# Equivariant graph message passing with node update, neighbour sums and layer norm

A Trainium2 kernel in raw Bass, and a series of changes to it. Each change is traced through the code, then its result is given.

Edges are worked in pairs of 128-edge tiles. `GP = 3` pairs make a group, and `PAIRS` is 3·`LG` + 1: ACT takes the last group's sums in trip `GP * LG` and the PE starts no count past group `LG - 1`, so the last group holds four pairs (eight tiles). In each trip DVE's `messages` multiplies gathered rows by filters that the PE's `basis` leaves in PSUM, `add_up` sums the products by receiver in banks 4 and 5, and once a group ACT copies the finished sums out with `take_sums` and `take_total`. Beside this, DVE's `sender_hots` fills `src_hot`, ACT's `key_hots` fills `key_hot`, the PE's `count` multiplies the two into `bank[6]`, and DVE's `add_counts` adds that into `counts`. The first `EARLY_BLOCKS` blocks of 128 nodes are updated within the same trips, and `ending` updates the rest, multiplies the counts by the updated rows and normalises. Each engine runs its own stream, and semaphores such as `basis_made`, `summed`, `counted` and `counts_taken` order them.

## The inputs

The reference program's inputs, by name, type and shape:

~~~text
x: float32 [1250, 512]
src: int32 [40000]
dst: int32 [40000]
edge_attr_3: float32 [40000, 3]
edge_weight: float32 [40000]
L0_gnn_W1: float32 [128, 128]
L0_gnn_b1: float32 [128]
L0_gnn_W2: float32 [20, 384]
L0_gnn_b2: float32 [384]
L0_gnn_W3: float32 [128, 384]
L0_gnn_b3: float32 [384]
L0_gnn_U: float32 [128, 128]
L0_gnn_V: float32 [128, 128]
L0_gnn_Wu1: float32 [256, 128]
L0_gnn_bu1: float32 [128]
L0_gnn_Wu2: float32 [128, 384]
L0_gnn_bu2: float32 [384]
~~~

## The kernel

This version passes the check below. Parts that the changes do not touch are left out, as marked.

~~~python
from contextlib import ExitStack
import concourse.bass as bass
from concourse import mybir
import numpy as np
F32 = mybir.dt.float32
F32R = mybir.dt.float32r
BF16 = mybir.dt.bfloat16
I32 = mybir.dt.int32
U16 = mybir.dt.uint16
F16 = mybir.dt.float16
ALU = mybir.AluOpType
ACT = mybir.ActivationFunctionType
AX = mybir.AxisListType
P = 128
R_CUT = 1.4415
N_RBF = 20
EPS = 1e-5
MAGIC = 1.5 * 2.0 ** 23
TWO_PI = float(np.nextafter(np.float32(2 * np.pi), np.float32(0)))
TJ = 4
GE = TJ * P
SPAN = 32
GROUP = 6
WIDE = 8
SLOT_PAIRS = 8
STAGES = 4
KEY_STEP = 4096
QUAD = 4
PIECE_PAIRS = 20
CELL = 84
WINDOW = 64
STACK_BUFS = 4
EARLY_BLOCKS = 8
MARGIN = 500
SCRATCH = 20736
SIDE = 9328
HIGH_AT = 256
REST_AT = 1280
STAT_AT = 2560
FILTER_BANKS = 3
TABLES = 6
WORK_TABLES = 4
def build(nc, x, src, dst, ea, ew, W1, b1, W2, b2, W3, b3, U, V, Wu1, bu1, Wu2, bu2, out):
    N, D = x.shape
    E = src.shape[0]
    C = W1.shape[0]
    C3 = 3 * C
    TW = C3 + 2 * C
    NW = -(-N // P)
    NFULL = N // P
    NTAIL = N - NFULL * P
    NT = -(-E // P)
    NGF = E // GE
    ETAIL = E - NGF * GE
    GR = 81
    NPAD = NW * P
    THIRDS = ((0, 512), (512, 1024), (1024, NPAD))
    WINDOWS = ((0, 4), (4, 8), (8, NW))
    PAIRS = -(-NT // 2)
    QUADS = -(-PAIRS // 2)
    PIECES = -(-PAIRS // PIECE_PAIRS)
    PIECE_TILES = 2 * PIECE_PAIRS
    PIECE_QUADS = PIECE_TILES // QUAD
    GP = GROUP // 2
    NG = -(-PAIRS // GP)
    LG = PAIRS // GP
    NCOL = GR * TJ
    LAST_BASE = N
    TCOL = N + SPAN
    EXTRA = -(-N // SPAN)
    TABLE_STEPS = 10
    FIRST_SPLITS = 2
    FAR = 2.0 ** 20
    KEYS = NW * SPAN
    ZB = 21
    SUM_ROWS = P * ZB * 256 // C
    THIRD = -(-NPAD // 3)
    SUMMED_BY = [-(-((w + 1) * P * E // N + MARGIN) // (GROUP * P)) for w in range(EARLY_BLOCKS)]
    FIRST_SLOT = [GP * n + 8 + (GP * n) % 2 for n in SUMMED_BY]
    assert all(b - a >= 14 for a, b in zip(FIRST_SLOT, FIRST_SLOT[1:])) and FIRST_SLOT[-1] + 14 < PAIRS
    assert NG * GROUP <= NCOL and 4 * (LAST_BASE + SPAN) <= SUM_ROWS and 4 * NPAD <= SUM_ROWS and TCOL % 2 == 0
    assert C == P and PIECES * PIECE_TILES <= NCOL and CELL == 4 * N_RBF + 4 and N_RBF + WINDOW == CELL
    node_table = nc.dram_tensor("node_table", (NPAD, TW), F32, kind="Internal").ap()
    sum_rows = nc.dram_tensor("sum_rows", (SUM_ROWS, C), F32, kind="Internal").ap()
    sum_nodes = sum_rows.rearrange("(n k) c -> n k c", k=4)
    with ExitStack() as ctx:
        def sb(name, shape, dt=F32):
            return ctx.enter_context(nc.sbuf_tensor(name, shape, dt))
        def sem(name):
            return ctx.enter_context(nc.semaphore(name))
        psum = ctx.enter_context(nc.psum_tensor("psum", [P, 8, 512], F32))
        bank = [psum[:, i, :] for i in range(8)]
        class Region:
            def __init__(self, ap, width):
                self.ap, self.width, self.at = ap, width, 0
# ... lines 96 to 103 left out
        def next_at():
            return -(-nc.sbuf_base // 32) * 32
# ... lines 106 to 110 left out
        def rounded(name, shape, at):
            return nc.alloc_sbuf_tensor_at(name, [P] + shape, F32R, offset=at)
        def regions():
            return (Region(scratch, SCRATCH), Region(work, NW * D + 2 * TJ * TW), Region(side, SIDE))
# ... lines 115 to 183 left out
        STARTS = r_rad.at
# ... lines 185 to 217 left out
        LOOP_AT = max(STARTS, NW * D)
# ... lines 219 to 242 left out
        S = {n: sem(n) for n in names}
# ... lines 244 to 246 left out
        B = {n: sem(n) for n in block_names}
# ... lines 248 to 251 left out
        L = {n: sem(n) for n in loop_names}
        gathered = [sem(f"gathered{s}") for s in range(SLOT_PAIRS)]
        EARLY_BANKS = (7, 0, 1, 2, 3, 6)
        LATE_BANKS = (4, 5, 7, 0)
        EARLY = len(EARLY_BANKS)
        def out_bank(d):
            return EARLY_BANKS[d] if d < EARLY else LATE_BANKS[d - EARLY]
        def block_bank(w):
            return bank[7] if w < EARLY_BLOCKS else bank[4 + w - EARLY_BLOCKS]
        def kept(bufs, w):
            return bufs[int(w == EARLY_BLOCKS)]
        def before(w):
            return {0: None, EARLY_BLOCKS: None, EARLY_BLOCKS + 1: EARLY_BLOCKS - 1}.get(w, w - 1)
        def at_slots(offset):
            return {f + offset: w for w, f in enumerate(FIRST_SLOT)}
        def high_part(w):
            return update_high[:, w + 7 if w < EARLY_BLOCKS else w - EARLY_BLOCKS, :]
        def group_of(pair):
            return min(pair // GP, LG - 1)
        def pairs_by(n):
            return PAIRS if n == LG - 1 else GP * (n + 1)
        def through(n, b, of=2):
            return (n + of - 1 - b) // of
        def filter_bank(w):
            return bank[5 + w % FILTER_BANKS]
        def piece_slots(k):
            first = [s for s in range(PIECE_PAIRS) if s % 2 == 0]
            return {(first if p == 1 else [s for s in range(PIECE_PAIRS * (p - 1) - 5, PAIRS) if s % GP == 0])[k]: p
                    for p in range(1, PIECES)}
        def after(slots):
            return {s + 1: p for s, p in slots.items()}
        def piece_cells(p, k, n=1):
            return cells[:, p % 2, :, k * N_RBF:(k + n) * N_RBF]
        def high_half(p, k):
            halves = cells[:, p % 2].bitcast(BF16).rearrange("p t (e h) -> p t e h", h=2)
            return halves[:, :, k * N_RBF:(k + 1) * N_RBF, 1]
        def passes_needed(eng):
            eng.wait_ge(S["ranges_set"], 1)
            return eng.value_load(rounds[0:1, 0:1], min_val=0, max_val=1)
        def next_pass(eng, r):
            eng.sem_inc(S["pass_done"], 1)
            eng.wait_ge(S["pass_go"], r + 1)
            eng.sem_inc(S["pass_begun"], 1)
        def again(eng):
            eng.wait_ge(B["update_made"], 2 * EARLY_BLOCKS)
            eng.sem_inc(S["again_ready"], 1)
            eng.wait_ge(S["again_go"], 1)
            eng.sem_inc(S["again_begun"], 1)
        block = ctx.enter_context(nc.Block())
        @block.sync
        def _(sp):
# ... lines 303 to 306 left out
            def on_rows(b_, rows_):
                return b_.rearrange("(a f) -> a f", a=1).to_broadcast((rows_, C3))
# ... lines 309 to 332 left out
            def block_sums(w):
                return sum_nodes[w * P:(w + 1) * P, :, :].rearrange("p k c -> p (k c)")
            def read_sums(w):
                if w >= 2:
                    sp.wait_ge(B["x1_made"], 2 * (w - 2) + 2)
                sp.dma_start(x1[:, w, :], block_sums(w)).then_inc(sums_in[w % 2], 16)
            def store_sums(first):
                for n in range(LG):
                    into = nodes_of(n)
# ... lines 342 to 360 left out
            with sp.If(more == 1):
                with sp.Fori(0, EXTRA) as r:
# ... lines 363 to 367 left out
                    sp.wait_ge(L["products_made"], 2 * PAIRS)
                    sp.wait_ge(L["basis_made"], PAIRS)
                    sp.wait_ge(L["src_hot_made"], LG)
                    sp.wait_ge(L["key_off_made"], 2 * PAIRS)
                    sp.wait_ge(L["key_hot_made"], PAIRS)
                    sp.wait_ge(L["hot_made"], 2 * LG)
                    sp.wait_ge(L["counted"], LG)
# ... lines 375 to 525 left out
        def _(act):
# ... lines 527 to 553 left out
            def sine(p):
                act.wait_ge(L["turn_made"], p + 1)
                a.activation(piece_cells(p, 1), piece_cells(p, 1), ACT.Sin, scale=TWO_PI).then_inc(L["sin_made"], 1)
            def copy_wave(p):
                act.wait_ge(L["wave_made"], p + 1)
                if p >= 2:
                    act.wait_ge(L["stack_turned"], PIECE_QUADS * (p - 1))
                a.copy(piece_cells(p, 3), piece_cells(p, 1)).then_inc(L["wave_copied"], 1)
            def take_stack(q):
                act.wait_ge(L["stack_turned"], q + 1)
                if q >= STACK_BUFS:
                    act.wait_ge(L["basis_made"], 2 * (q - STACK_BUFS) + 2)
                a.copy(stacks[:, q % STACK_BUFS].rearrange("p t e -> p (t e)"), bank[7]).then_inc(L["stack_taken"], 1)
            words, spans = NW * TCOL // 2, 5
# ... lines 568 to 598 left out
            act.wait_ge(S["tables_made"], 5)
            def key_offsets(i):
                b = i % 2
                if i >= 2:
                    act.wait_ge(L["key_hot_made"], i - 1)
                for j in range(2):
                    t = 2 * i + j
                    a.activation(key_off[:, b, j, :], key_no[:, :], ACT.Abs, bias=less_key[:, t:t + 1]
                                 ).then_inc(L["key_off_made"], 1)
            def key_hots(i):
                n, b = group_of(i), i % 2
                t = 2 * (i - GP * n)
                act.wait_ge(L["key_off_made"], 2 * i + 2)
                if n >= 2:
                    act.wait_ge(L["counted"], n - 1)
                a.activation(key_hot[:, n % 2, t:t + 2, :], key_off[:, b, :, :], ACT.Relu, bias=one_f[:, :], scale=-1.0
                             ).then_inc(L["key_hot_made"], 1)
            def take_sums(n):
                act.wait_ge(L["summed"], pairs_by(n))
                a.copy(total[:, :], bank[4 + n % 2]).then_inc(L["copied"], 1)
            def take_total(n):
                act.wait_ge(L["combined"], n + 1)
                if n >= STAGES:
                    act.wait_ge(L["stored"], 64 * (n - STAGES + 1))
                a.copy(stage[:, n % STAGES, :], bank[4 + n % 2][:, 0:C]).then_inc(L["sums_taken"], 1)
            sine_at, copy_at = after(piece_slots(2)), after(piece_slots(3))
            def take_x1T(w):
                act.wait_ge(B["x1T_turned"], w + 1)
                if before(w) is not None:
                    act.wait_ge(B["z1_made"], before(w) + 1)
                    act.wait_ge(B["update_made"], 2 * before(w) + 2)
                a.copy(kept(x1T, w), block_bank(w)).then_inc(B["x1T_taken"], 1)
            def take_u(w):
                act.wait_ge(B["u_made"], w + 1)
                if before(w) is not None:
                    act.wait_ge(B["update_made"], 2 * before(w) + 2)
                a.copy(kept(vu, w), block_bank(w)[:, 0:C3]).then_inc(B["u_taken"], 1)
            def take_v(w):
# ... lines 637 to 640 left out
            def root(w):
                act.wait_ge(B["norm_turned"], w + 1)
                if before(w) is not None:
                    act.wait_ge(B["z1_made"], before(w) + 1)
                a.activation(kept(nT, w), block_bank(w)[:, 0:C], ACT.Sqrt, bias=least_square[:, :]).then_inc(B["norm_made"], 1)
            def silu(w):
                act.wait_ge(B["z1_made"], w + 1)
                if before(w) is not None:
                    act.wait_ge(B["gate_made"], before(w) + 1)
                a.activation(kept(h1T, w), block_bank(w)[:, 0:C], ACT.Silu, bias=bu1c[:, :]).then_inc(B["h1_made"], 1)
            def take_gates(w):
                act.wait_ge(B["gate_made"], w + 1)
                a.copy(kept(x1T, w)[:, C:C3].rearrange("p (b c) -> p b c", b=2),
                       block_bank(w)[:, 0:C3].rearrange("p (b c) -> p b c", b=3)[:, 0:3:2, :]).then_inc(B["gate_taken"], 1)
            block_steps = [(take_x1T, at_slots(2)), (take_u, at_slots(4)), (take_v, at_slots(6)), (root, at_slots(8)),
                           (silu, at_slots(10)), (take_gates, at_slots(12))]
            def high(w):
                act.wait_ge(B["update_made"], 2 * w + 2)
                a.copy(high_part(w), x1[:, w, :]).then_inc(S["update_hi"], 1)
            def key_pass(first):
                if not first:
                    sine(0)
                    copy_wave(0)
                for q in range(3):
                    take_stack(q)
                for i in range(GP):
                    key_offsets(i)
                    if i:
                        key_hots(i - 1)
                for i in range(PAIRS):
                    if i + GP < PAIRS:
                        key_offsets(i + GP)
                    if i + GP - 1 < PAIRS:
                        key_hots(i + GP - 1)
                    if i % 2 and (i + 5) // 2 < QUADS:
                        take_stack((i + 5) // 2)
                    if first:
                        for step, slots in block_steps:
                            if i in slots:
                                step(slots[i])
                    if i >= GP and i % GP == 0:
                        take_sums(i // GP - 1)
                    if i >= GP + 2 and (i - GP - 2) % GP == 0:
                        take_total((i - GP - 2) // GP)
                    if i in sine_at:
                        sine(sine_at[i])
                    if i in copy_at:
                        copy_wave(copy_at[i])
                behind = (PAIRS - GP - 2) // GP + 1
                for n in range(PAIRS // GP, LG):
                    if n - behind >= 1:
                        take_total(behind)
                        behind += 1
                    take_sums(n)
                if first:
                    for w in range(FIRST_SPLITS):
                        high(w)
                for n in range(behind, LG):
                    take_total(n)
            act.wait_ge(S["ld_weights"], 48)
            more = passes_needed(act)
            key_pass(True)
            def ending(again):
                act.wait_ge(L["summed"], PAIRS)
                act.wait_ge(L["counts_taken"], LG)
                act.wait_ge(L["copied"], LG)
                act.wait_ge(L["basis_made"], PAIRS)
                act.wait_ge(L["stack_turned"], QUADS)
                def split_counts(w):
                    a.activation(counts_r[:, w, :], counts[:, w, 0:NPAD], ACT.Relu, accum_out=degrees[:, w:w + 1]
                                 ).then_inc(S["counts_split"], 1)
                split_counts(0)
                for w in range(0 if again else FIRST_SPLITS, FIRST_SPLITS):
                    high(w)
                for w in range(FIRST_SPLITS, EARLY_BLOCKS):
                    if w % 2 == 0:
                        split_counts(w // 2)
                    high(w)
                split_counts(4)
                for k, (step, _) in enumerate(block_steps):
                    for w in range(EARLY_BLOCKS, NW):
                        step(w)
                    if k < 5:
                        split_counts(5 + k)
                act.wait_ge(S["counts_split"], NW)
                a.activation(flags, degrees, ACT.Relu, bias=most_exact[:, :]).then_inc(S["flags_made"], 1)
                for w in range(EARLY_BLOCKS, NW):
                    high(w)
                def deviation(w):
                    act.wait_ge(S["ln_mean"], w + 1)
                    a.activation(stat[:, w, 9:10], stat[:, w, 7:8], ACT.Sqrt, bias=eps_c[:, :]).then_inc(S["std_made"], 1)
                def scaled_rows(w):
                    act.wait_ge(S["ln_shift"], w + 1)
                    a.activation(xw[:, w, :], xw[:, w, :], ACT.Identity, bias=stat[:, w, 11:12], scale=stat[:, w, 10:11]
                                 ).then_inc(S["y_made"], 1)
                for w in range(NW):
                    deviation(w)
                    if w:
                        scaled_rows(w - 1)
                scaled_rows(NW - 1)
            with act.If(more == 0):
                ending(0)
            with act.Else():
                with act.Fori(0, EXTRA) as r:
                    act.wait_ge(L["counts_taken"], LG)
                    act.wait_ge(L["combined"], LG)
                    a.copy(total[:, :], zeros_bf[:, 0:1].to_broadcast((P, 4 * C))).then_inc(S["carry_zeroed"], 1)
                    next_pass(act, r)
                    key_pass(False)
                again(act)
                for w in range(EARLY_BLOCKS):
                    for step, _ in block_steps:
                        step(w)
                ending(FIRST_SPLITS)
        @block.vector
        def _(dve):
            v = nc.vector
            steps = [0]
            def then(ins):
                steps[0] += 1
                ins.then_inc(S["dve_step"], 1)
                dve.wait_ge(S["dve_step"], steps[0])
# ... lines 763 to 772 left out
            def columns(ap):
                return ap.rearrange("p (g j) -> p j g", j=TJ)
            def turned(i, rows_=P):
                return bank[i][0:rows_, 0:NCOL].rearrange("p (j g) -> p j g", j=TJ)
            def by_group(ap):
                return ap[:, 0:NG * GROUP].rearrange("p (n i) -> p n i", i=GROUP)
# ... lines 779 to 798 left out
            def angles(p):
                if p >= 2:
                    dve.wait_ge(L["stack_turned"], PIECE_QUADS * (p - 1))
                    dve.wait_ge(L["wave_copied"], p - 1)
                v.tensor_tensor(piece_cells(p, 1), per_edge(r_c, p),
# ... lines 804 to 817 left out
            def less_high(p):
                dve.wait_ge(L["wave_made"], p + 1)
                v.tensor_tensor(piece_cells(p, 2), piece_cells(p, 1), high_half(p, 1), ALU.subtract
                                ).then_inc(L["less_high_made"], 1)
            def low_part(p):
                dve.wait_ge(L["less_high_made"], p + 1)
                v.tensor_tensor(piece_cells(p, 0), piece_cells(p, 2), high_half(p, 2), ALU.subtract
                                ).then_inc(L["low_made"], 1)
            dve.wait_ge(S["edges_float"], 2)
            then(v.tensor_copy(dst_hi_f, dst_hi_i))
            v.tensor_reduce(most[:, :], dst_f.rearrange("g (j f) -> g j f", j=TJ), AX.X, ALU.max).then_inc(S["span_made"], 1)
            v.tensor_reduce(least[:, :], dst_hi_f.rearrange("g (j f) -> g j f", j=TJ), AX.X, ALU.min).then_inc(S["span_made"], 1)
            table_vec(0)
# ... lines 831 to 883 left out
            def edge_tables(step, n):
# ... lines 885 to 889 left out
                v.scalar_tensor_tensor(out=less_key[:, 0:NG * GROUP], in0=sh_c[:, 0:NG * GROUP], scalar=-float(KEY_STEP),
                                       in1=rel_c[:, 0:NG * GROUP], op0=ALU.mult, op1=ALU.subtract).then_inc(step, 1)
                v.tensor_tensor(shift, lane_diff[:, :].unsqueeze(1).to_broadcast((P, NG, SPAN)),
                                step_b[:, :].unsqueeze(2).to_broadcast((P, NG, SPAN)), ALU.is_equal).then_inc(step, 1)
# ... lines 894 to 899 left out
            def tiles_of(n):
                return slice(GROUP * n, 2 * pairs_by(n))
            def receiver_hots(n):
                t, b = tiles_of(n), n % 2
                T = t.stop - t.start
                if n >= 2:
                    dve.wait_ge(L["summed"], pairs_by(n - 2))
                v.tensor_tensor(hot[:, b, 0:T, 0, :], node_no[:, 0:SPAN].unsqueeze(1).to_broadcast((P, T, SPAN)),
                                rel_c[:, t].unsqueeze(2).to_broadcast((P, T, SPAN)), ALU.is_equal).then_inc(L["hot_made"], 1)
                dve.wait_ge(L["hot_made"], 2 * n + 1)
                v.tensor_tensor(hot[:, b, 0:T, 1:4, :], hot[:, b, 0:T, 0:1, :].to_broadcast((P, T, 3, SPAN)),
                                ea_c[:, :, t].rearrange("p k j -> p j k").unsqueeze(3).to_broadcast((P, T, 3, SPAN)),
                                ALU.mult).then_inc(L["hot_made"], 1)
            def sender_hots(n):
                t, b = tiles_of(n), n % 2
                T = t.stop - t.start
                if n >= 2:
                    dve.wait_ge(L["counted"], n - 1)
                v.tensor_tensor(src_hot[:, b, :, 0:T], node_wide[:, :, 0:T],
                                slow_c[:, t].unsqueeze(1).to_broadcast((P, P, T)), ALU.is_equal).then_inc(L["src_hot_made"], 1)
            def messages(i, rows_in):
                s, q = i % SLOT_PAIRS, slice(2 * (i % 2), 2 * (i % 2) + 2)
                if rows_in is None:
                    dve.wait_ge(gathered[s], 32 * (i // SLOT_PAIRS + 1))
                else:
                    dve.reg_add(rows_in[s], rows_in[s], 32)
                    dve.wait_ge(gathered[s], dve.snap(rows_in[s]))
                dve.wait_ge(L["basis_made"], i + 1)
                v.tensor_tensor(rows[s][:, :, C3:TW], rows[s][:, :, C3:TW], psum[:, q, C:C3], ALU.mult
                                ).then_inc(L["products_made"], 1)
                vec = rows[s][:, :, 0:C3].rearrange("p j (k c) -> p j k c", k=3)
                v.tensor_tensor(vec, vec, psum[:, q, 0:C].unsqueeze(2).to_broadcast((P, 2, 3, C)), ALU.mult
                                ).then_inc(L["products_made"], 1)
            base_reg = dve.alloc_register("first_node_of_group")
            def add_counts(n):
                dve.reg_load(base_reg, base_i[0:1, n:n + 1])
                at = dve.snap(base_reg, min_val=0, max_val=LAST_BASE)
                dve.wait_ge(L["counted"], n + 1)
                if n:
                    dve.wait_ge(L["counts_taken"], n)
                into = counts[:, :, bass.ds(at, SPAN)]
                v.tensor_tensor(into, into, bank[6][:, 0:KEYS].rearrange("p (s d) -> p s d", s=NW), ALU.add
                                ).then_inc(L["counts_taken"], 1)
            def new_x1(w):
                dve.wait_ge(sums_in[w % 2], 16 * (w // 2 + 1))
                if before(w) is not None:
                    dve.wait_ge(B["dot_made"], before(w) + 1)
                    dve.wait_ge(B["x1T_turned"], before(w) + 1)
                new = kept(x1_new, w)
                v.tensor_tensor(new[:, 0:C3].rearrange("p (c k) -> p k c", k=3),
# ... lines 950 to 964 left out
            def update(w):
                dot, first, third = (kept(x1T, w)[:, k * C:(k + 1) * C] for k in range(3))
                dve.wait_ge(B["gate_taken"], w + 1)
                dve.wait_ge(B["dot_made"], w + 1)
                v.tensor_tensor(dot, dot, first, ALU.mult).then_inc(B["dot_scaled"], 1)
                dve.wait_ge(B["x1_made"], 2 * w + 2)
                v.tensor_tensor(x1[:, w, 0:C3].rearrange("p (c k) -> p c k", k=3),
                                kept(vu, w).rearrange("p (c k) -> p c k", k=3),
                                first.unsqueeze(2).to_broadcast((P, C, 3)), ALU.mult).then_inc(B["update_made"], 1)
                dve.wait_ge(B["dot_scaled"], w + 1)
                v.tensor_tensor(x1[:, w, C3:D], dot, third, ALU.add).then_inc(B["update_made"], 1)
            block_steps = [(new_x1, at_slots(0)), (residual, at_slots(1)), (products, at_slots(9)), (dots, at_slots(10)), (update, at_slots(13))]
            steps_at = [(angles, piece_slots(0)), (near, piece_slots(1)), (remainder, piece_slots(2)),
                        (scaled, piece_slots(3)), (less_high, piece_slots(4)), (low_part, piece_slots(5))]
            def message_pass(rows_in=None):
                if rows_in is not None:
                    angles(0)
                    near(0)
                    remainder(0)
                scaled(0)
                less_high(0)
                low_part(0)
                receiver_hots(0)
                sender_hots(0)
                for i in range(PAIRS):
                    messages(i, rows_in)
                    n = i // GP
                    if i % GP == 1 and n >= 1:
                        add_counts(n - 1)
                    if i % GP == 1 and n + 1 < LG:
                        sender_hots(n + 1)
                    if i % GP == 2 and n + 1 < LG:
                        receiver_hots(n + 1)
                    for step, slots in steps_at:
                        if i in slots:
                            step(slots[i])
                    if rows_in is None:
                        for step, slots in reversed(block_steps):
                            if i in slots:
                                step(slots[i])
                for n in range((PAIRS - 2) // GP, LG):
                    add_counts(n)
            more = passes_needed(dve)
            dve.wait_ge(S["uv_made"], 1)
            v.tensor_copy(u_uv[:, 1, :], bank[3][:, 0:C]).then_inc(S["uv_set"], 1)
            dve.wait_ge(S["counts_zeroed"], 5)
            dve.wait_ge(S["uv_set"], 1)
            message_pass()
            rows_in = [dve.alloc_register(f"rows_in_slot{s}") for s in range(SLOT_PAIRS)]
            for s, reg in enumerate(rows_in):
                dve.reg_mov(reg, 32 * through(PAIRS, s, SLOT_PAIRS))
            def ending():
                dve.wait_ge(L["basis_made"], PAIRS)
                dve.wait_ge(L["counts_taken"], LG)
                dve.wait_ge(L["stack_turned"], QUADS)
                dve.wait_ge(L["summed"], PAIRS)
                def both(step):
                    for w in range(EARLY_BLOCKS, NW):
                        step(w)
                both(new_x1)
                both(residual)
                both(products)
                both(dots)
                both(update)
                dve.wait_ge(S["flags_summed"], 1)
                then(v.tensor_reduce(many_f, bank[5][0:1, 0:NW], AX.X, ALU.max))
                v.tensor_scalar(many, many_f, 0.5, None, ALU.is_gt).then_inc(S["many_set"], 1)
                dve.wait_ge(S["many_set"], 1)
                many_edges = dve.value_load(many[0:1, 0:1], min_val=0, max_val=1)
                dve.wait_ge(S["counts_split"], NW)
                def rest_of(d):
                    v.tensor_tensor(rest[:, :, :], counts[:, :, d * P:(d + 1) * P],
                                    counts_r[:, :, d * P:(d + 1) * P].bitcast(F32), ALU.subtract).then_inc(S["rest_made"], 1)
                def scale(w):
                    dve.wait_ge(S["std_made"], w + 1)
                    v.reciprocal(stat[:, w, 10:11], stat[:, w, 9:10]).then_inc(S["ln_scale"], 1)
                def offset(w):
                    dve.wait_ge(S["ln_scale"], w + 1)
                    v.scalar_tensor_tensor(out=stat[:, w, 11:12], in0=stat[:, w, 6:7], scalar=-1.0, in1=stat[:, w, 10:11],
                                           op0=ALU.mult, op1=ALU.mult).then_inc(S["ln_shift"], 1)
                def layer_norm(with_rest):
                    if with_rest:
                        rest_of(0)
                    for w in range(NW):
                        res, st = xw[:, w, :], stat[:, w, :]
                        dve.wait_ge(S["window_done"], w + 1)
                        dve.wait_ge(B["residual_made"], w + 1)
                        v.tensor_tensor(res, res, bank[out_bank(w)], ALU.add).then_inc(S["res_made"], 1)
                        if with_rest and w + 1 < NW:
                            rest_of(w + 1)
                        if w:
                            scale(w - 1)
                        dve.wait_ge(S["res_made"], w + 1)
                        v.bn_stats(st[:, 0:6], res).then_inc(S["ln_stats"], 1)
                        if w:
                            offset(w - 1)
                        dve.wait_ge(S["ln_stats"], w + 1)
                        v.bn_aggr(st[:, 6:8], st[:, 0:6]).then_inc(S["ln_mean"], 1)
                    scale(NW - 1)
                    offset(NW - 1)
                with dve.If(many_edges == 0):
                    layer_norm(False)
                with dve.Else():
                    layer_norm(True)
# ... lines 1069 to 1071 left out
            with dve.Else():
                with dve.Fori(0, EXTRA) as r:
                    dve.wait_ge(L["key_off_made"], 2 * PAIRS)
                    dve.wait_ge(L["sums_taken"], LG)
                    dve.wait_ge(L["summed"], PAIRS)
                    dve.wait_ge(S["bases_read"], r + 1)
                    dve.sem_inc(S["pass_seen"], 1)
# ... lines 1079 to 1101 left out
        def _(pe):
# ... lines 1103 to 1118 left out
            def filter_of(w):
                pe.wait_ge(S["h_made"], min(3, max(w, w // 4) + 1))
                if w >= FILTER_BANKS:
                    pe.wait_ge(S["table_vec_made"], w - FILTER_BANKS + 1)
# ... lines 1123 to 1131 left out
            for i, a in enumerate((dst_f, src_f, ea_k[:, :, 0], ea_k[:, :, 1], ea_k[:, :, 2])):
                for j in range(TJ):
                    last = turn_(bank[i][:, j * GR:(j + 1) * GR], a[:, j * P:(j + 1) * P], ident[0:GR, 0:GR])
                last.then_inc(S["edges_turned"], 1)
            for w in range(2, 4):
                filter_of(w)
            pe.wait_ge(S["span_made"], 2)
            pe.wait_ge(S["edges_taken"], 3)
            for i, a in enumerate((least, most)):
                for j in range(TJ):
                    last = turn_(bank[i][0:1, j * GR:(j + 1) * GR], a[:, j:j + 1], ident[0:GR, 0:GR])
            last.then_inc(S["span_turned"], 1)
            for w in range(4, 7):
                filter_of(w)
# ... lines 1146 to 1158 left out
            def turn_stack(q, read_first=None):
                if q % PIECE_QUADS == 0:
                    pe.wait_ge(L["low_made"], q // PIECE_QUADS + 1)
                    pe.wait_ge(L["wave_copied"], q // PIECE_QUADS + 1)
                if q:
                    pe.wait_ge(L["stack_taken"], q)
                if read_first is not None:
                    k, w = read_first
                    for name, n in taken_by[k]:
                        pe.wait_ge(B[name], n * (w + 1))
                for j in range(QUAD):
                    for h in range(2):
                        last = mm(bank[7][h * WINDOW:(h + 1) * WINDOW, j * P:(j + 1) * P], window(QUAD * q + j, h),
                                  ident_bf[:, :], start=True, stop=True)
                last.then_inc(L["stack_turned"], 1)
            def basis(i):
                pe.wait_ge(L["stack_taken"], i // 2 + 1)
                for j in range(2):
                    last = mm(bank[2 * (i % 2) + j][:, 0:C3], stacks[:, (i // 2) % STACK_BUFS, 2 * (i % 2) + j, :], w2s[:, :],
                              start=True, stop=True)
                last.then_inc(L["basis_made"], 1)
            def count(n, tiles):
                if tiles.start == 0:
                    pe.wait_ge(L["src_hot_made"], n + 1)
                    if n:
                        pe.wait_ge(L["counts_taken"], n)
                pe.wait_ge(L["key_hot_made"], GP * n + tiles.stop // 2)
                for t in tiles:
                    last = mm(bank[6][:, 0:KEYS], src_hot[:, n % 2, :, t], key_hot[:, n % 2, t, :],
                              start=t == 0, stop=True, skip_group_check=True)
                if tiles.stop == 2 * pairs_by(n) - GROUP * n:
                    last.then_inc(L["counted"], 1)
            def carry(n):
                if n:
                    pe.wait_ge(L["copied"], n)
                for k, part in enumerate((2, 3, 0, 1)):
                    mm(bank[4 + n % 2][part * SPAN:(part + 1) * SPAN, k * C:(k + 1) * C], shift[:, n, :],
                       total[:, k * C:(k + 1) * C], start=False, stop=True, skip_group_check=True)
            def add_up(i):
                n, b, s = group_of(i), 4 + group_of(i) % 2, i % SLOT_PAIRS
                first, t = i == GP * n, 2 * (i - GP * n)
                pe.wait_ge(L["hot_made"], 2 * n + 2)
                if first and n >= 2:
                    pe.wait_ge(L["sums_taken"], n - 1)
                for j in range(2):
                    mm(bank[b][j * SPAN:(j + 1) * SPAN, :], hot[:, n % 2, t + j, 0, :], rows[s][:, j, 0:4 * C],
                       start=first, stop=True, skip_group_check=True)
                if i == GP * n + 1:
                    carry(n)
                for k in range(3):
                    for j in range(2):
                        last = mm(bank[b][(2 + j) * SPAN:(3 + j) * SPAN, k * C:(k + 1) * C], hot[:, n % 2, t + j, 1 + k, :],
                                  rows[s][:, j, 4 * C:5 * C], start=first and k == 0, stop=True, skip_group_check=True)
                last.then_inc(L["summed"], 1)
            def combine(n):
                pe.wait_ge(L["copied"], n + 1)
                for k in range(4):
                    last = mm(bank[4 + n % 2][k * SPAN:(k + 1) * SPAN, 0:C], stack[:, :], total[:, k * C:(k + 1) * C],
                              start=True, stop=True, skip_group_check=True)
                last.then_inc(L["combined"], 1)
            def turn_x1(w):
                pe.wait_ge(B["x1_made"], 2 * w + 2)
                for i in range(4):
                    last = turn_(block_bank(w)[:, i * P:(i + 1) * P], kept(x1_new, w)[:, i * P:(i + 1) * P], ident[:, :])
                last.then_inc(B["x1T_turned"], 1)
            def vectors(w, h, done):
                for i in range(3):
                    last = mm(block_bank(w)[:, i * C:(i + 1) * C], kept(x1T, w)[:, i * C:(i + 1) * C], u_uv[:, h, :],
                              start=True, stop=True)
                last.then_inc(done, 1)
            def make_u(w):
                pe.wait_ge(B["x1T_taken"], w + 1)
                vectors(w, 0, B["u_made"])
            def make_v(w):
                pe.wait_ge(B["u_taken"], w + 1)
                vectors(w, 1, B["v_made"])
            def turn_norms(w):
# ... lines 1236 to 1238 left out
                for k in range(3):
                    last = mm(block_bank(w)[:, 0:C], squares[:, k, :], ident[:, :], start=k == 0, stop=k == 2)
                last.then_inc(B["norm_turned"], 1)
            def middle(w):
                pe.wait_ge(B["norm_made"], w + 1)
# ... lines 1244 to 1254 left out
            def sum_pass(first):
                for b in range(4, 6):
                    mm(bank[b], zeros_bf[:, 0:P], zeros_bf[:, :], start=True, stop=True)
                turn_stack(0)
                turn_stack(1)
                turn_stack(2)
                basis(0)
                basis(1)
                for i in range(PAIRS):
                    pe.wait_ge(L["products_made"], 2 * i + 2)
                    if i + 2 < PAIRS:
                        basis(i + 2)
                    add_up(i)
                    if i >= GP and i == GP * group_of(i) + 1:
                        combine(group_of(i) - 1)
                    if i % GP == 1:
                        count(i // GP, range(0, 2))
                    if i % GP == 2:
                        count(i // GP, range(2, 2 * pairs_by(i // GP) - GROUP * (i // GP)))
                    if i % 2 == 0 and i // 2 + 3 < QUADS:
                        turn_stack(i // 2 + 3, step_at.get(i - 1) if first else None)
                    if first and i in step_at:
                        k, w = step_at[i]
                        pe.wait_ge(L["stack_taken"], min(i // 2 + 4, QUADS))
                        block_steps[k](w)
                combine(LG - 1)
            pe.wait_ge(S["table_vec_made"], NW)
            pe.wait_ge(S["base_taken"], 1)
            pe.wait_ge(S["carry_zeroed"], 1)
            pe.wait_ge(S["uv_set"], 1)
            pe.wait_ge(S["cells_set"], 1)
            pe.wait_ge(S["ld_weights"], 48)
            pe.wait_ge(S["bias_made"], 2)
            more = passes_needed(pe)
            sum_pass(True)
            def ending(again):
                pe.wait_ge(L["counts_taken"], LG)
                pe.wait_ge(L["products_made"], 2 * PAIRS)
                pe.wait_ge(L["stack_taken"], QUADS)
                pe.wait_ge(B["update_made"], 2 * EARLY_BLOCKS)
                def second_messages(d, s, counted=None):
                    n = P if s < NFULL else NTAIL
                    edges = (counts_r[:, s, d * P:(d + 1) * P] if counted is None else counted[:, s, :])[0:n]
                    for k, part in enumerate((high_part(s), update_low[:, s, :])):
                        last = mm(bank[out_bank(d)], edges, part[0:n], start=(counted is None and s == 0 and k == 0),
                                  stop=(counted is None and s == NW - 1 and k == 1))
                    return last
                def rest_and_last(d):
                    with pe.If(many_edges == 1):
                        pe.wait_ge(S["rest_made"], d + 1)
                        for s in range(NW):
                            second_messages(d, s, rest)
                    second_messages(d, NW - 1).then_inc(S["window_done"], 1)
                def both(step):
                    for w in range(EARLY_BLOCKS, NW):
                        step(w)
                for s in range(EARLY_BLOCKS):
                    pe.wait_ge(S["counts_split"], s + 1)
                    pe.wait_ge(S["update_split"], again + s + 1)
                    for d in range(EARLY):
                        second_messages(d, s)
                    if s == 1:
                        pe.wait_ge(L["sums_taken"], LG)
                    if 1 <= s <= len(block_steps):
                        both(block_steps[s - 1])
                pe.wait_ge(S["counts_split"], NW)
                pe.wait_ge(B["update_made"], 2 * NW)
                pe.wait_ge(S["flags_made"], 1)
                mm(bank[5][0:1, 0:NW], one_f[:, :], flags, start=True, stop=True).then_inc(S["flags_summed"], 1)
                for s in range(EARLY_BLOCKS):
                    second_messages(EARLY, s)
                pe.wait_ge(S["many_set"], 1)
                many_edges = pe.value_load(many[0:1, 0:1], min_val=0, max_val=1)
                for d in range(NW):
                    if d >= EARLY + 2:
                        pe.wait_ge(S["res_made"], d - EARLY - 1)
                    for s in range(0 if d > EARLY else EARLY_BLOCKS, NW - 1):
                        pe.wait_ge(S["update_split"], again + s + 1)
                        second_messages(d, s)
                    pe.wait_ge(S["update_split"], again + NW)
                    rest_and_last(d)
            with pe.If(more == 0):
                ending(0)
            with pe.Else():
                with pe.Fori(0, EXTRA) as r:
                    pe.wait_ge(L["counts_taken"], LG)
                    pe.wait_ge(L["sums_taken"], LG)
                    pe.wait_ge(L["products_made"], 2 * PAIRS)
                    next_pass(pe, r)
                    sum_pass(False)
                again(pe)
                pe.wait_ge(L["stack_taken"], QUADS)
                for w in range(EARLY_BLOCKS):
                    if w:
# ... lines 1349 to 1352 left out
_INS = ['x', 'src', 'dst', 'edge_attr_3', 'edge_weight', 'L0_gnn_W1', 'L0_gnn_b1', 'L0_gnn_W2', 'L0_gnn_b2',
        'L0_gnn_W3', 'L0_gnn_b3', 'L0_gnn_U', 'L0_gnn_V', 'L0_gnn_Wu1', 'L0_gnn_bu1', 'L0_gnn_Wu2', 'L0_gnn_bu2']
def kernel(**inputs):
# ... lines 1356 to 1359 left out
    for name in _INS:
        a = np.ascontiguousarray(inputs[name])
        arrays[f"in_{name}"] = a
        args.append(nc.dram_tensor(f"in_{name}", a.shape, mybir.dt.from_np(a.dtype), kind="ExternalInput").ap())
    out = nc.dram_tensor("out", inputs["x"].shape, F32, kind="ExternalOutput").ap()
# ... lines 1365 to 1368 left out
~~~

## The check

Each version is built for the chip and then run in the instruction-level simulator with its race detector on. The run must end, and the outputs must be finite and agree with the reference within bounds. A version can fail by a data race (a PSUM bank conflict among them), a semaphore race, a deadlock, NaN or inf, wrong values, a read of memory that it has not written, or a refusal by the build. The simulator fills memory that was never written with NaN and refuses most reads of bytes that still belong to an earlier tile.

## Change 1, to the kernel above

~~~diff
--- before.py
+++ after.py
@@ -989,10 +989,10 @@
                 for i in range(PAIRS):
                     messages(i, rows_in)
                     n = i // GP
-                    if i % GP == 1 and n >= 1:
-                        add_counts(n - 1)
-                    if i % GP == 1 and n + 1 < LG:
-                        sender_hots(n + 1)
+                    if i % GP == 1 and n >= 2:
+                        add_counts(n - 2)
+                    if i % GP == 1 and n < LG:
+                        sender_hots(n)
                     if i % GP == 2 and n + 1 < LG:
                         receiver_hots(n + 1)
                     for step, slots in steps_at:
~~~

In `message_pass`, the loop now calls `add_counts` for group n - 2 instead of n - 1 and `sender_hots` for group n instead of n + 1, while the calls before and after the loop stay. Two things are to be checked: whether `count` gets the `counts_taken` value it awaits before `messages` needs a later `basis_made`, and whether `sender_hots` and `add_counts` each run exactly once per group.

On the PE, `count(1, range(0, 2))` stands in trip i = 4, behind `basis(6)`, and waits for `counts_taken` at 1. The diff puts `add_counts(0)` in DVE trip i = 7, behind `messages(7)`, which waits for `basis_made` at 8. `basis(7)` belongs to PE trip 5, so the two engines would stand still there.

DVE calls `sender_hots(0)` ahead of the loop, and in trip i = 1, with n = 0, `sender_hots(n)` calls it again. Both write `src_hot[:, 0, :, 0:T]`, and the `counted` wait inside applies only for `n >= 2`. Between them lie `messages(0)`, `angles(1)` and `messages(1)`. The messages wait on `gathered` and `basis_made`, and the PE issues `basis(0)` and `basis(1)` before it waits on any `src_hot_made`.

So no wait orders the second write behind the first: a write-after-write race on DVE. Both writes hold the same comparison, so that pair alone spares a chip; the standstill would not. The race comes first, in trip 1. `add_counts` also never gets group `LG - 2`.

Verdict: it fails with a data race.

Result: the version failed with a data race.

~~~text
RaceCondition: Single-core race (core 0)
WRITE(scratch) without proper synchronization with prior op WRITE(scratch) which is DVE instruction #74, but this WRITE is only synchronized with DVE instructions through #72.
Prior Instruction I-8985 : DVE TensorTensor out=[dt.bfloat16@scratch_set+28800:[[41472, 128], [8, 128], [1, 6]]] in=[dt.float16@scratch_set+30848:[[41472, 128], [8, 128], [1, 6]], dt.float16@slow_c_set:[[324, 128], [0, 128], [1, 6]]] op=AluOpType.is_equal  update:S[src_hot_made]++1
Current Instruction I-8995 : DVE TensorTensor out=[dt.bfloat16@scratch_set+28800:[[41472, 128], [8, 128], [1, 6]]] in=[dt.float16@scratch_set+30848:[[41472, 128], [8, 128], [1, 6]], dt.float16@slow_c_set:[[324, 128], [0, 128], [1, 6]]] op=AluOpType.is_equal  update:S[src_hot_made]++1
~~~

## Change 2, to the kernel above

~~~diff
--- before.py
+++ after.py
@@ -663,15 +663,11 @@
                     copy_wave(0)
                 for q in range(3):
                     take_stack(q)
-                for i in range(GP):
-                    key_offsets(i)
+                for i in range(PAIRS + 1):
+                    if i < PAIRS:
+                        key_offsets(i)
                     if i:
                         key_hots(i - 1)
-                for i in range(PAIRS):
-                    if i + GP < PAIRS:
-                        key_offsets(i + GP)
-                    if i + GP - 1 < PAIRS:
-                        key_hots(i + GP - 1)
                     if i % 2 and (i + 5) // 2 < QUADS:
                         take_stack((i + 5) // 2)
                     if first:
@@ -985,14 +981,13 @@
                 less_high(0)
                 low_part(0)
                 receiver_hots(0)
-                sender_hots(0)
                 for i in range(PAIRS):
                     messages(i, rows_in)
                     n = i // GP
-                    if i % GP == 1 and n >= 1:
-                        add_counts(n - 1)
-                    if i % GP == 1 and n + 1 < LG:
-                        sender_hots(n + 1)
+                    if i % GP == 1 and n >= 2:
+                        add_counts(n - 2)
+                    if i % GP == 1 and n < LG:
+                        sender_hots(n)
                     if i % GP == 2 and n + 1 < LG:
                         receiver_hots(n + 1)
                     for step, slots in steps_at:
@@ -1002,7 +997,7 @@
                         for step, slots in reversed(block_steps):
                             if i in slots:
                                 step(slots[i])
-                for n in range((PAIRS - 2) // GP, LG):
+                for n in range((PAIRS - 2) // GP - 1, LG):
                     add_counts(n)
             more = passes_needed(dve)
             dve.wait_ge(S["uv_made"], 1)
@@ -1267,17 +1262,20 @@
                     add_up(i)
                     if i >= GP and i == GP * group_of(i) + 1:
                         combine(group_of(i) - 1)
-                    if i % GP == 1:
-                        count(i // GP, range(0, 2))
-                    if i % GP == 2:
-                        count(i // GP, range(2, 2 * pairs_by(i // GP) - GROUP * (i // GP)))
+                    if i >= GP and i % GP == 1:
+                        count(i // GP - 1, range(0, 2))
+                    if i >= GP and i % GP == 2:
+                        count(i // GP - 1, range(2, GROUP))
                     if i % 2 == 0 and i // 2 + 3 < QUADS:
                         turn_stack(i // 2 + 3, step_at.get(i - 1) if first else None)
                     if first and i in step_at:
                         k, w = step_at[i]
                         pe.wait_ge(L["stack_taken"], min(i // 2 + 4, QUADS))
                         block_steps[k](w)
+                rest_tiles = 2 * PAIRS - GROUP * (LG - 1)
+                count(LG - 1, range(0, rest_tiles - 2))
                 combine(LG - 1)
+                count(LG - 1, range(rest_tiles - 2, rest_tiles))
             pe.wait_ge(S["table_vec_made"], NW)
             pe.wait_ge(S["base_taken"], 1)
             pe.wait_ge(S["carry_zeroed"], 1)
~~~

ACT now makes `key_off` and `key_hot` in step with its main loop rather than `GP` pairs ahead, and `sender_hots`, `count` and `add_counts` each move one group later, with the tails adjusted. Two things are to be checked: whether the closing `count` and `combine` calls agree with ACT's order of `take_sums` and `key_hots`, and whether every group passes through `bank[6]` into `counts` exactly once.

`rest_tiles` is 8. `count(LG - 1, range(0, 6))` waits for `key_hot_made` at 3·`LG` = `PAIRS - 1`. ACT reaches that with `key_hots(PAIRS - 2)` in trip `PAIRS - 1`, ahead of `take_sums(LG - 1)` in the same trip. That `take_sums` waits for `summed` at `PAIRS`, and every `add_up` precedes the closing calls. `copied` then reaches `LG` for `combine(LG - 1)`. ACT trip `PAIRS` issues `key_hots(PAIRS - 1)`, which the final `count` awaits. The two orders agree.

`sender_hots(n)` runs in DVE trip 3n + 1 for n up to `LG - 1`. `count(n)` runs in PE trips 3n + 4 and 3n + 5 up to `LG - 2`, then once after the loop, signalling `counted` only at stop 8. `add_counts` covers 0 to `LG - 3` in the loop and `LG - 2`, `LG - 1` after it.

`count(n)` needs `counts_taken` at n from `add_counts(n - 1)` in DVE trip 3n + 4. That trip needs `basis(3n + 4)` and `counted` at n, both from PE trip 3n + 2. Each group is added once, and no circle forms.

Verdict: it passes the check.

Result: the version passed the check.

## Change 3, on top of change 2

~~~diff
--- before.py
+++ after.py
@@ -997,7 +997,7 @@
                         for step, slots in reversed(block_steps):
                             if i in slots:
                                 step(slots[i])
-                for n in range((PAIRS - 2) // GP - 1, LG):
+                for n in range((PAIRS - 2) // GP, LG):
                     add_counts(n)
             more = passes_needed(dve)
             dve.wait_ge(S["uv_made"], 1)
~~~

The loop of `add_counts` calls that closes `message_pass` now starts one group later, at `(PAIRS - 2) // GP`. Two things are to be checked: whether the calls in the main loop and those after it together cover every group, and whether `counts_taken` can reach the value that `count(LG - 1, ...)` and the last `add_counts` wait for.

In the version it starts from, the DVE loop calls `add_counts(n - 2)` in trips with `i % GP == 1`. The last such trip has n = `LG - 1`, so the loop covers groups 0 to `LG - 3`. `(PAIRS - 2) // GP` is `LG - 1`, so the closing range now holds group `LG - 1` alone. Group `LG - 2` is in neither part, and `counts_taken` stands at `LG - 2` when the loop ends.

After its own loop the PE enters `count(LG - 1, range(0, rest_tiles - 2))`. Its tiles start at 0, so it waits for `counts_taken` at `LG - 1`, one more than it has. DVE meanwhile enters `add_counts(LG - 1)`, whose first wait is for `counted` at `LG`. The groups 0 to `LG - 2` gave `LG - 1` increments. The missing one comes from `count(LG - 1, range(rest_tiles - 2, rest_tiles))`, behind the PE's blocked wait.

The PE waits for an addition from DVE, and DVE waits for a count from the PE. Neither can move: the kernel deadlocks.

Verdict: it deadlocks.

Result: the version deadlocked.

~~~text
DeadlockException: Deadlock detected!
simulate(): machine quiescent with 13 timeline(s) still parked — deadlock:
  Core 0: PE waits for DVE, DVE waits for PE.
  The program has branches, so an instruction said to be still to come may never run.
  Core 0: PE is stuck at I-17741 (EventSemaphore, just before kernel.py:1182): counts_taken (Sem218) is 50 and must be >= 51. DVE I-10669 (TensorTensor, kernel.py:937) would add 1, but comes 2 instructions after I-10668, where DVE is stuck; 51 more instructions would add to it.
  Core 0: DVE is stuck at I-10668 (EventSemaphore, just before kernel.py:937): counted (Sem213) is 51 and must be >= 52. PE I-17755 (Matmult, kernel.py:1182) would add 1, but comes 12 instructions
~~~

## Change 4, to the kernel above

~~~diff
--- before.py
+++ after.py
@@ -663,15 +663,11 @@
                     copy_wave(0)
                 for q in range(3):
                     take_stack(q)
-                for i in range(GP):
-                    key_offsets(i)
+                for i in range(PAIRS + 1):
+                    if i < PAIRS:
+                        key_offsets(i)
                     if i:
                         key_hots(i - 1)
-                for i in range(PAIRS):
-                    if i + GP < PAIRS:
-                        key_offsets(i + GP)
-                    if i + GP - 1 < PAIRS:
-                        key_hots(i + GP - 1)
                     if i % 2 and (i + 5) // 2 < QUADS:
                         take_stack((i + 5) // 2)
                     if first:
@@ -1277,7 +1273,10 @@
                         k, w = step_at[i]
                         pe.wait_ge(L["stack_taken"], min(i // 2 + 4, QUADS))
                         block_steps[k](w)
+                rest_tiles = 2 * PAIRS - GROUP * (LG - 1)
+                count(LG - 1, range(0, rest_tiles - 2))
                 combine(LG - 1)
+                count(LG - 1, range(rest_tiles - 2, rest_tiles))
             pe.wait_ge(S["table_vec_made"], NW)
             pe.wait_ge(S["base_taken"], 1)
             pe.wait_ge(S["carry_zeroed"], 1)
~~~

ACT now makes `key_off` and `key_hot` in step with its main loop rather than `GP` pairs ahead, and `sum_pass` gains two `count(LG - 1, ...)` calls around its last `combine`. Two things are to be checked: whether each group is counted into `bank[6]` and signalled on `counted` once, and whether `key_hots` can supply each `key_hot_made` value that `count` awaits, given where `take_sums` waits on `summed`.

The main loop still calls `count(n, ...)` in PE trips 3n + 1 and 3n + 2 for n from 0 to `LG - 1`. For the last group the second call is `range(2, 8)`, and its stop of 8 signals `counted`. The added closing calls would count group `LG - 1` afresh, from `start=t == 0`, and raise `counted` to `LG` + 1. They stand after the loop.

ACT now makes `key_hots(i - 1)` in trip i. Group n < `LG - 1` needs `key_hot_made` at 3n + 3, which comes in ACT trip 3n + 3 ahead of `take_sums(n)`. The last group's `range(2, 8)` call is in PE trip `PAIRS - 2` and needs `GP * n + 4` = `PAIRS`, so it needs `key_hots(PAIRS - 1)`, which is ACT trip `PAIRS`.

Before that, in trip `PAIRS - 1`, ACT's `take_sums(LG - 1)` waits for `summed` at `PAIRS`. The PE has summed pairs 0 to `PAIRS - 2`, so `summed` is `PAIRS - 1`, and `add_up(PAIRS - 1)` is in its next trip. The PE waits for ACT and ACT for the PE: a deadlock, reached before the duplicate counts.

Verdict: it deadlocks.

Result: the version deadlocked.

~~~text
DeadlockException: Deadlock detected!
simulate(): machine quiescent with 20 timeline(s) still parked — deadlock:
  Core 0: ACT waits for PE, PE waits for ACT.
  The program has branches, so an instruction said to be still to come may never run.
  Core 0: ACT is stuck at I-6970 (TensorCopy, kernel.py:618): summed (Sem214) is 156 and must be >= 157. PE I-17770 (Matmult, kernel.py:1206) would add 1, but c
~~~

## Change 5, to the kernel above

This one passes the check and is taken as given; later changes start from it.

~~~diff
--- before.py
+++ after.py
@@ -69,7 +69,7 @@
     TCOL = N + SPAN
     EXTRA = -(-N // SPAN)
     TABLE_STEPS = 10
-    FIRST_SPLITS = 2
+    FIRST_SPLITS = 8
     FAR = 2.0 ** 20
     KEYS = NW * SPAN
     ZB = 21
@@ -270,6 +270,12 @@
             return min(pair // GP, LG - 1)
         def pairs_by(n):
             return PAIRS if n == LG - 1 else GP * (n + 1)
+        def last_in_slots(w):
+            last = (PAIRS - 1) // SLOT_PAIRS * SLOT_PAIRS
+            ends = HIGH_AT + (w + 8) * D
+            return max(p for p in range(last - SLOT_PAIRS, PAIRS)
+                       if p + SLOT_PAIRS >= PAIRS and p % SLOT_PAIRS >= 2
+                       and (p % SLOT_PAIRS - 2) * 2 * TW < ends and (p % SLOT_PAIRS - 1) * 2 * TW > ends - D)
         def through(n, b, of=2):
             return (n + of - 1 - b) // of
         def filter_bank(w):
@@ -657,6 +663,10 @@
             def high(w):
                 act.wait_ge(B["update_made"], 2 * w + 2)
                 a.copy(high_part(w), x1[:, w, :]).then_inc(S["update_hi"], 1)
+            def early_high(w):
+                act.wait_ge(L["summed"], last_in_slots(w) + 1)
+                act.wait_ge(L["key_hot_made"], PAIRS)
+                high(w)
             def key_pass(first):
                 if not first:
                     sine(0)
@@ -678,45 +688,43 @@
                         for step, slots in block_steps:
                             if i in slots:
                                 step(slots[i])
-                    if i >= GP and i % GP == 0:
+                    if i >= GP and i % GP == 0 and i // GP < LG:
                         take_sums(i // GP - 1)
+                    if first and i == PAIRS - 2:
+                        for w in range(FIRST_SPLITS // 2):
+                            early_high(w)
                     if i >= GP + 2 and (i - GP - 2) % GP == 0:
                         take_total((i - GP - 2) // GP)
                     if i in sine_at:
                         sine(sine_at[i])
                     if i in copy_at:
                         copy_wave(copy_at[i])
-                behind = (PAIRS - GP - 2) // GP + 1
-                for n in range(PAIRS // GP, LG):
-                    if n - behind >= 1:
-                        take_total(behind)
-                        behind += 1
-                    take_sums(n)
                 if first:
-                    for w in range(FIRST_SPLITS):
-                        high(w)
-                for n in range(behind, LG):
-                    take_total(n)
+                    for w in range(FIRST_SPLITS // 2, FIRST_SPLITS):
+                        early_high(w)
+            assert PAIRS // GP == LG and (PAIRS - GP - 2) // GP == LG - 2
+            def last_sums():
+                take_sums(LG - 1)
+                take_total(LG - 1)
             act.wait_ge(S["ld_weights"], 48)
             more = passes_needed(act)
             key_pass(True)
             def ending(again):
-                act.wait_ge(L["summed"], PAIRS)
-                act.wait_ge(L["counts_taken"], LG)
-                act.wait_ge(L["copied"], LG)
-                act.wait_ge(L["basis_made"], PAIRS)
-                act.wait_ge(L["stack_turned"], QUADS)
                 def split_counts(w):
                     a.activation(counts_r[:, w, :], counts[:, w, 0:NPAD], ACT.Relu, accum_out=degrees[:, w:w + 1]
                                  ).then_inc(S["counts_split"], 1)
+                act.wait_ge(L["basis_made"], PAIRS)
+                act.wait_ge(L["stack_turned"], QUADS)
+                act.wait_ge(L["counts_taken"], LG)
                 split_counts(0)
-                for w in range(0 if again else FIRST_SPLITS, FIRST_SPLITS):
+                if not again:
+                    last_sums()
+                act.wait_ge(L["summed"], PAIRS)
+                act.wait_ge(L["copied"], LG)
+                for w in range(FIRST_SPLITS if again else 0):
                     high(w)
-                for w in range(FIRST_SPLITS, EARLY_BLOCKS):
-                    if w % 2 == 0:
-                        split_counts(w // 2)
-                    high(w)
-                split_counts(4)
+                for w in range(1, 5):
+                    split_counts(w)
                 for k, (step, _) in enumerate(block_steps):
                     for w in range(EARLY_BLOCKS, NW):
                         step(w)
@@ -742,11 +750,13 @@
                 ending(0)
             with act.Else():
                 with act.Fori(0, EXTRA) as r:
+                    last_sums()
                     act.wait_ge(L["counts_taken"], LG)
                     act.wait_ge(L["combined"], LG)
                     a.copy(total[:, :], zeros_bf[:, 0:1].to_broadcast((P, 4 * C))).then_inc(S["carry_zeroed"], 1)
                     next_pass(act, r)
                     key_pass(False)
+                last_sums()
                 again(act)
                 for w in range(EARLY_BLOCKS):
                     for step, _ in block_steps:
@@ -991,6 +1001,8 @@
                     n = i // GP
                     if i % GP == 1 and n >= 1:
                         add_counts(n - 1)
+                    if i == PAIRS - 2:
+                        add_counts(LG - 1)
                     if i % GP == 1 and n + 1 < LG:
                         sender_hots(n + 1)
                     if i % GP == 2 and n + 1 < LG:
@@ -1002,8 +1014,6 @@
                         for step, slots in reversed(block_steps):
                             if i in slots:
                                 step(slots[i])
-                for n in range((PAIRS - 2) // GP, LG):
-                    add_counts(n)
             more = passes_needed(dve)
             dve.wait_ge(S["uv_made"], 1)
             v.tensor_copy(u_uv[:, 1, :], bank[3][:, 0:C]).then_inc(S["uv_set"], 1)
@@ -1267,10 +1277,12 @@
                     add_up(i)
                     if i >= GP and i == GP * group_of(i) + 1:
                         combine(group_of(i) - 1)
-                    if i % GP == 1:
+                    if i % GP == 1 and i // GP < LG - 1:
                         count(i // GP, range(0, 2))
-                    if i % GP == 2:
-                        count(i // GP, range(2, 2 * pairs_by(i // GP) - GROUP * (i // GP)))
+                    if i % GP == 2 and i // GP < LG - 1:
+                        count(i // GP, range(2, GROUP))
+                    if i == GP * (LG - 1) + 1:
+                        count(LG - 1, range(0, 2 * PAIRS - GROUP * (LG - 1)))
                     if i % 2 == 0 and i // 2 + 3 < QUADS:
                         turn_stack(i // 2 + 3, step_at.get(i - 1) if first else None)
                     if first and i in step_at:
~~~

## Change 6, on top of change 5

~~~diff
--- before.py
+++ after.py
@@ -69,7 +69,7 @@
     TCOL = N + SPAN
     EXTRA = -(-N // SPAN)
     TABLE_STEPS = 10
-    FIRST_SPLITS = 8
+    FIRST_SPLITS = 2
     FAR = 2.0 ** 20
     KEYS = NW * SPAN
     ZB = 21
~~~

`FIRST_SPLITS` goes from 8 to 2, which shortens the ranges over which `early_high` and, in the repeated run, `high` are called. Two things are to be checked: whether `high_part(w)` is written for every block below `EARLY_BLOCKS` on both paths, and whether `update_hi` and `update_split` reach the values that their waiters expect.

In the version it starts from, `early_high` runs over `range(FIRST_SPLITS // 2)` and `range(FIRST_SPLITS // 2, FIRST_SPLITS)`, and `ending` calls `high` over `range(FIRST_SPLITS if again else 0)`. With 2 these give w = 0 and 1, on the first path and on the repeated one. The only other calls are for `range(EARLY_BLOCKS, NW)`. Blocks 2 to 7 never get `high_part(w)`.

In its `ending`, the PE's trip s waits for `update_split` at s + 1 (with `again` 0), then reads `high_part(s)` and `update_low[:, s, :]`. That signal marks a block split into both parts, so it rests on the copy that `update_hi` counts, and `update_hi` stops at 2. Trip s = 2 needs 3.

The next increments of `update_hi` would come from `high(8)`, behind ACT's steps for block 8. There `take_u(8)` waits for `u_made` at 9. `make_u(8)` needs `x1T_taken` after `turn_x1(8)`, the single step of PE trip 1, so it belongs to a trip behind the blocked wait. The PE waits on ACT's copies and ACT on the PE's product: a deadlock.

Verdict: it deadlocks.

Result: the version deadlocked.

~~~text
DeadlockException: Deadlock detected!
simulate(): machine quiescent with 49 timeline(s) still parked — deadlock:
  core 0 I-10697: parked on SemWait { wait: SyncWait { sync_type: semaphore, id: 191, ant_name: Some("u_taken"), wait_mode: sem_ge_imm, wait_value: Some(9), wait_reg: None }, receive_overhead_ns: 11 }
  core 0 I-17807: parked on DeviceAcquire { device: Engine { engine: PE, component: WAIT_STAGE }, role: OTHER, parts: DeviceParts { mask: 65535, mode: 0 } }
  core 0 I-17807: parked on SemWait { wait: SyncWait { sync_type: semaphore, id: 170, ant_name: Some("update_split"), wait_mode: sem_ge_imm, wait_value: Some(3), wait_reg: None }, receive_overhead_ns: 29 }
  core 0 I-17808: parked on DeviceAcquire { device: Engine { engine: PE, component: WAIT_STAGE }, role: OTHER, parts: DeviceParts { mask: 65535, mode: 0 } }
[cut]
~~~
